# A change to a kernel

A Trainium2 kernel in raw Bass. Each change is traced through the code before it is run; then its result is given, and at the end why.

## The inputs

From the reference program:

~~~python
kernel_name = 'mk_conv_preact_d4_conv_nhwc96_04ac01'
~~~

The reference program's inputs, by name, type and shape:

~~~text
x: float32 [8, 64, 64, 96]
L0_conv_in_proj_w: float32 [384, 96]
L0_conv_conv_w: float32 [192, 1, 3, 3]
L0_conv_conv_b: float32 [192]
L0_conv_x_proj_w: float32 [152, 192]
L0_conv_dt_projs_w: float32 [768, 6]
L0_conv_A_logs: float32 [768, 16]
L0_conv_Ds: float32 [768]
L0_conv_dt_projs_bias: float32 [768]
L0_conv_norm_w: float32 [192]
L0_conv_norm_b: float32 [192]
L0_conv_out_proj_w: float32 [96, 192]
L1_conv_in_proj_w: float32 [384, 96]
L1_conv_conv_w: float32 [192, 1, 3, 3]
L1_conv_conv_b: float32 [192]
L1_conv_x_proj_weight: float32 [4, 38, 192]
L1_conv_dt_projs_weight: float32 [4, 192, 6]
L1_conv_dt_projs_bias: float32 [4, 192]
L1_conv_A_logs: float32 [768, 16]
L1_conv_Ds: float32 [768]
L1_conv_direction_Bs: float32 [4, 16]
L1_conv_pf_w1: float32 [32, 2]
L1_conv_pf_b1: float32 [32]
L1_conv_pf_w2: float32 [4, 32]
L1_conv_pf_b2: float32 [4]
L1_conv_ln_g: float32 [192]
L1_conv_ln_b: float32 [192]
L1_conv_out_proj_w: float32 [96, 192]
L2_conv_in_proj_w: float32 [384, 96]
L2_conv_conv_w: float32 [192, 1, 3, 3]
L2_conv_conv_b: float32 [192]
L2_conv_x_proj_weight: float32 [4, 38, 192]
L2_conv_dt_projs_weight: float32 [4, 192, 6]
L2_conv_dt_projs_bias: float32 [4, 192]
L2_conv_A_logs: float32 [768, 16]
L2_conv_Ds: float32 [768]
L2_conv_ln_gamma: float32 [192]
L2_conv_ln_beta: float32 [192]
L2_conv_out_proj_w: float32 [96, 192]
L3_conv_in_proj_w: float32 [384, 96]
L3_conv_conv_w: float32 [192, 1, 3, 3]
L3_conv_conv_b: float32 [192]
L3_conv_x_proj_weight: float32 [4, 38, 192]
L3_conv_dt_projs_weight: float32 [4, 192, 6]
L3_conv_dt_projs_bias: float32 [4, 192]
L3_conv_A_logs: float32 [768, 16]
L3_conv_Ds: float32 [768]
L3_conv_ln_gamma: float32 [192]
L3_conv_ln_beta: float32 [192]
L3_conv_out_proj_w: float32 [96, 192]
~~~

## The kernel

This version passes the check below. Parts that the changes do not touch are left out, as marked.

~~~python
from contextlib import ExitStack
import numpy as np
import concourse.bass as bass
from concourse import mybir
ALU = mybir.AluOpType
ACT = mybir.ActivationFunctionType
AX_X = mybir.AxisListType.X
F32 = mybir.dt.float32
F32R = mybir.dt.float32r
U32 = mybir.dt.uint32
P = 128
HH = WW = 64
L = HH * WW
DM = 96
DI = 192
DB = DI - P
K = 4
N = 16
R = 6
XD = R + 2 * N
G8 = P // N
UN = DI // G8
UA = P // G8
CH = 1024
NC = L // CH
SL = 512
NS = L // SL
BLK = L // P
RDA = 4
RH = 8
LEAD = 5
Z_AT = (6, 16)
ACT_STEPS = {6: [("soft", 0, 0)], 8: [("split", 2)], 9: [("soft", 0, 1)], 10: [("soft", 0, 2)], 11: [("soft", 0, 3)],
             12: [("soft", 0, 4)], 16: [("soft", 1, 0)], 17: [("soft", 1, 1)], 18: [("soft", 1, 2), ("split", 0)],
             19: [("soft", 1, 3)], 20: [("split", 1)], 21: [("soft", 1, 4)]}
REST_AT, DU_B_AT, OUT_A_AT = (10, 21), 6, 22
POOL_STEPS = {7: [("split", 2)], 10: [("soft", 0, 0)], 12: [("soft", 0, 1)], 14: [("soft", 0, 2)], 15: [("split", 0)],
              18: [("split", 1)], 22: [("soft", 1, 0)], 25: [("soft", 1, 1)]}
CREDIT = 32
PADW = WW + 2
LAYERS = [
# ... lines 42 to 46 left out
def unit_place(t):
    if t < UA:
        return True, t % 4, t // 4
    return False, (t - UA) % 2, (t - UA) // 2
def by_columns(ap):
    return ap.rearrange("p (h w) -> p w h", w=WW)
def span(i, n):
    return slice(i * n, (i + 1) * n) if isinstance(i, int) else bass.ds(i * n, n)
def by_order(spec):
    d = spec["dirs"]
    return list(range(K)) if d[0] == "g" else [d.index(kind) for kind in ("n", "rn", "w", "rw")]
def build(nc, B, layers, t_in, out):
    ctx = ExitStack()
    with ctx:
        def sb(name, shape, dt=F32):
            return ctx.enter_context(nc.sbuf_tensor(name, shape, dt))
        def sem(name):
            return ctx.enter_context(nc.semaphore(name))
        def dram(name, shape):
            return nc.dram_tensor(name, shape, F32, kind="Internal").ap()
# ... lines 67 to 73 left out
        w_in = sb("w_in", [DM, 2 * DI])
# ... lines 75 to 83 left out
        V_D, V_DTB, V_CB, V_G, V_B, V_DS = 0, 4, 8, 9, 10, 13
# ... lines 85 to 98 left out
        SHARED = 36 * CH
        with nc.sbuf_tensor("split_parts", [P, 12 * CH], F32R) as parts:
            pass
        arena = sb("arena", [P, SHARED])
        at = [0]
        def place(n, start=None):
            if start is not None:
                at[0] = start
            a = arena[:, at[0]:at[0] + n]
            at[0] += n
            return a
# ... lines 110 to 126 left out
        xdt = [place(L), place(L)]
        x_in = place(L)
        xn = place(PADW * PADW)
        xn_img = xn[0:DM, :].rearrange("p (h w) -> p h w", w=PADW)
        xdr = [place(L, 6 * L), place(L)]
        tok_x = place(BLK * DI, 2 * L)
        tok_g = [place(BLK * DI, 0)]
        permA, permB = zip(*[(place(L), place(L)) for _ in range(2)])
        xdt_tab = [place(L), place(L)]
        tok_g.append(place(BLK * DI))
        x_all = place(L, 7 * L)
        xg = place(L, 0)
        gates = place(L, 6 * L), place(L, 8 * L)
        sq = [place(2 * SL, 3 * L), place(2 * SL)]
        rs = [place(SL) for _ in range(3)]
        xout = [place(SL) for _ in range(2)]
        yin = [(place(L, 0), place(L)), (place(L), place(L))]
        tok_o = [place(BLK * DI), place(BLK * DI)]
        ytok = [place(BLK * DI, 0)] + [place(BLK * DI) for _ in range(K - 1)]
        xg_tab = place(L)
        gates_tab = place(L, 0), place(L)
        spread = place(4 * 4 * P, 0)
        cw_rows = place(9 * DI, 2048)
        coords = place(K * L, 4096)
        hid = [place(SL), place(SL)]
        logit = [place(4 * P) for _ in range(3)]
        red = [place(P) for _ in range(3)]
        ps = ctx.enter_context(nc.psum_tensor("banks", [P, 8, 512], F32))
        def bank(i, rows=P, cols=512, row0=0):
            return ps[row0:row0 + rows, i, 0:cols]
        ps_dt = ps[:, 0:2, :].rearrange("p a b -> p (a b)")
        ps_du = [ps[:, 2 + 2 * i:4 + 2 * i, :].rearrange("p a b -> p (a b)") for i in range(2)]
        ps_y = ps[:, 6:8, :].rearrange("p a b -> p (a b)")
        class Count:
            def __init__(self, c, m, k):
                self.c, self.m, self.k = (c, m, k) if not isinstance(c, int) else (None, 0, c * m + k)
            def __add__(self, n):
                return Count(self.c, self.m, self.k + n) if self.c is not None else Count(0, 0, self.k + n)
            def __sub__(self, n):
                return self + -n
            def __mul__(self, n):
                return Count(self.c, self.m * n, self.k * n) if self.c is not None else Count(0, 0, self.k * n)
        class Signal:
            def __init__(self, name, per, credit=CREDIT):
                self.h, self.per, self.credit = sem(name), per, credit
            def at(self, gb, n):
                b, g0 = gb
                n = n if isinstance(n, Count) else Count(0, 0, n)
                v = g0 * self.per + n.k + self.credit
                assert v >= 0
                if n.c is not None:
                    v = n.c * n.m + v
                return v if isinstance(b, int) else b * self.per + v
        CHK = K * NC
        CONV_ENDS = [4 * (i // 3) + (1, 2, 4)[i % 3] for i in range(3 * NS // 2)]
        const_in = sem("const_in")
        const_ok = sem("const_ok")
        wts_in = sem("wts_in")
        wts_ok = sem("wts_ok")
        init_dve = sem("init_dve")
        setup_dve = sem("setup_dve")
        setup_exp = sem("setup_exp")
# ... lines 189 to 191 left out
        x_ld = Signal("x_loaded", 16, 0)
# ... lines 193 to 209 left out
        dt_f = Signal("dt_spread", CHK * UN)
        du_f = Signal("du_spread", CHK * UN)
        ex = Signal("decay_ready", CHK * UN)
        dbu = Signal("dbu_ready", CHK * UN)
        sc = Signal("scanned", CHK * UN)
        ca = Signal("carry_kept", CHK * UN)
        pr = Signal("times_c", CHK * UN)
        yq = Signal("y_summed", CHK * 6)
        ev = Signal("y_out", CHK * 2)
        stA = Signal("yA_stored", CHK * 16, 0)
        stB = Signal("yB_stored", CHK * 16, 0)
        z_pe = Signal("z_ready", CHK * 2)
        z_act = Signal("z_taken", CHK * 2)
        sp_a = Signal("softplus_abs", CHK * 2)
        sp_e = Signal("softplus_exp", CHK * 2)
        sp_w = Signal("softplus_one_plus", CHK * 2)
        sp_l = Signal("softplus_log", CHK * 2)
        sp_r = Signal("softplus_rest", CHK * 2)
        sp_s = Signal("softplus_partial", CHK * 2)
        dt_ok = Signal("dt_ready", CHK * 2)
# ... lines 230 to 235 left out
        zz_pe = Signal("gate_summed", 3 * NS // 2)
        zz_act = Signal("gate_ready", 2 * NS)
        mu_pe = Signal("mean_ready", NS)
        yc = Signal("y_centred", NS)
        sq_act = Signal("squares_ready", NS)
        va_pe = Signal("variance_ready", NS)
        ln_act = Signal("log_variance", NS)
        rs_act = Signal("rstd_ready", NS)
        yn = Signal("y_normed", NS)
        af = Signal("y_affine", NS)
        gt = Signal("y_gated", NS)
        op_pe = Signal("out_projected", NS)
        xo = Signal("x_out", NS)
        xo_st = [Signal(f"x_stored{i}", NS // 2 * 16, 0) for i in range(2)]
        tk_pe = Signal("tokens_turned", BLK // 2)
        tk_cp = Signal("tokens_copied", BLK // 2)
        tk_st = Signal("tokens_stored", 4 * 16, 0)
        tg = [Signal(f"tokens_gathered{i}", K // 2 * BLK * 16, 0) for i in range(2)]
        pm_cpA = Signal("gatheredA_copied", K * NS)
        pm_cpB = Signal("gatheredB_copied", K * NS)
        ga_pe = Signal("gatheredA_turned", K * NS)
        gb_pe = Signal("gatheredB_turned", K * NS)
        yt_ld = [Signal(f"scan_y_loaded{i}", 2 * 32, 0) for i in range(2)]
# ... lines 259 to 270 left out
        def reverse(kind):
            return "r" in kind
        def stored(kind):
            return int("w" in kind)
        def place_of(c, kind):
            return c * -1 + (NC - 1) if reverse(kind) else c
        def x_tiles(tab, k):
            return (xs_one, xs_two)[k % 2 if tab else 0]
        def ln_eps(li, rows=P):
            return vecA[0:rows, 11:12] if layers[li]["eps"] == 1e-6 else vecA[0:rows, 12:13]
        def per_layer():
            for i, spec in enumerate(layers):
                yield i, spec, i * B, spec["dirs"][0] == "g"
        def loaded(eng, li, b, c, k):
            s, one = (ld_mix, (2 + 2 * K) * 16) if mixed[li] else (ld_all, 64)
            alike = sum(q == mixed[li] for q in mixed[:li])
            eng.wait_ge(s[k % 2].h, s[k % 2].at((b, alike * B), Count(c, 2 * one, (k // 2 + 1) * one)))
        def nxt(c, k):
            return (c, k + 1) if k < K - 1 else (c + 1, 0)
        def chunks(eng, body):
            with eng.Fori(0, NC - 1) as c:
                for k in range(K):
                    body(c, k, False)
            for k in range(K):
                body(NC - 1, k, k == K - 1)
        def uno(c, k, t):
            return Count(c, K * UN, k * UN + t)
        def cno(c, k):
            return Count(c, K, k)
        def passed(eng):
            eng.sem_inc(step_done[eng], 1)
        def credit(eng, *signals):
            for s in signals:
                eng.sem_inc(s.h, CREDIT)
        @block.sync
        def _(sp):
            sp.wait_ge(init_dve, 1)
            for dst, src in ((ident[:], t_in["c_ident"]), (spread, t_in["c_spread"]), (gather8[:], t_in["c_gather8"]),
                             (mean192[:], t_in["c_mean192"]), (mean3[:], t_in["c_mean3"]), (order[:], t_in["c_order"])):
                sp.dma_start(dst, src).then_inc(const_in, 16)
            for li, spec, g0, tab in per_layer():
                src_x = t_in["x"] if li == 0 else stream[li - 1]
                dst_x = out if li == len(layers) - 1 else stream[li]
                nm = spec["name"] + "_"
                if li:
                    for i in range(2):
                        sp.wait_ge(xo_st[i].h, xo_st[i].at((0, g0), 0))
                loads = [(w_in[:], t_in[nm + "in_proj_w"]),
                         (cw_rows[0:DM, :], t_in[nm + "conv_w"].unsqueeze(0).broadcast_to([DM, 9 * DI])),
                         (w_dt[0:R, :], t_in[nm + spec["dtw"]]), (a_neg[:], t_in[nm + "A_logs"]),
# ... lines 321 to 325 left out
                for j, k in enumerate(by_order(spec)):
                    for dst, rows in ((w_xpA, slice(0, P)), (w_xpB, slice(P, DI))):
                        loads.append((dst[:, j * XD:(j + 1) * XD], t_in[nm + spec["xproj"]][rows, k * XD:(k + 1) * XD]))
                if tab:
                    loads += [(dir_b[R:R + N, :], t_in[nm + "direction_Bs"]),
                              (coords[0:2, :], t_in["c_coords"]),
                              (pf[0:2, 0:32], t_in[nm + "pf_w1"]), (pf[0:32, 32:33], t_in[nm + "pf_b1"]),
                              (pf[0:32, 36:40], t_in[nm + "pf_w2"]),
                              (pf[:, 40:44], t_in[nm + "pf_b2"].unsqueeze(0).broadcast_to([P, K]))]
                for dst, src in loads:
                    sp.dma_start(dst, src).then_inc(wts_in, 16)
                sp.wait_ge(wts_ok, ready[li])
                with sp.Fori(0, B) as b:
                    gb, tb, nb = (b, g0), (b, 0), (b, g0 - B * sum(is_tab[:li]))
                    ld = ld_mix if mixed[li] else ld_all
                    def load(c, k):
                        par = k % 2
                        sp.wait_ge(z_pe.h, z_pe.at(gb, cno(c, k) * 2))
                        passed(sp)
                        kind = spec["dirs"][k]
                        cols = span(place_of(c, kind), CH)
                        sp.dma_start(rank[0:R, :], xd_d[k, 0:R, cols]).then_inc(ld_r.h, 16)
                        sp.wait_ge(ev.h, ev.at(gb, (cno(c, k) - 1) * 2))
                        passed(sp)
                        sp.wait_ge(pr.h, pr.at(gb, (cno(c, k) - 1) * UN))
                        passed(sp)
                        sp.wait_ge(du_ok.h, du_ok.at(gb, cno(c, k) * 2))
                        passed(sp)
                        src, (xA, xB) = k if tab else stored(kind), x_tiles(tab, k)
                        sp.dma_start(xA, xs_d[src, 0:P, cols]).then_inc(ld[par].h, 16)
                        sp.dma_start(xB[0:DB, :], xs_d[src, P:DI, cols]).then_inc(ld[par].h, 16)
                        for dst, row in ((bt[par], R), (ct[par], R + N)):
                            if mixed[li]:
                                for m in range(K):
                                    alike = reverse(spec["dirs"][m]) == reverse(kind)
                                    src = (xd_d if alike else xr_d)[m, row:row + N, cols].unsqueeze(1).broadcast_to([N, G8 // K, CH])
                                    sp.dma_start(dst[m:P:K, :], src).then_inc(ld[par].h, 16)
                            else:
                                src = xd_d[k, row:row + N, cols].unsqueeze(1).broadcast_to([N, G8, CH])
                                sp.dma_start(dst, src).then_inc(ld[par].h, 16)
                    sp.dma_start(x_in[0:DM, :], src_x[b]).then_inc(x_ld.h, 16)
                    if tab:
                        for q in range(4):
                            blocks = slice(q * BLK // 4, (q + 1) * BLK // 4)
                            sp.wait_ge(tk_cp.h, tk_cp.at(tb, (q + 1) * BLK // 8))
                            sp.dma_start(xtok_d.rearrange("(n p) d -> p n d", p=P)[:, blocks, :],
                                         tok_x.rearrange("p (n d) -> p n d", d=DI)[:, blocks, :]).then_inc(tk_st.h, 16)
                        for k in range(K):
                            sp.wait_ge(pm_dve.h, pm_dve.at(gb, k + 1))
                            sp.wait_ge(pm_act.h, pm_act.at(gb, k + 1))
# ... lines 376 to 403 left out
                    def body(c, k, last):
                        if not last:
                            load(*nxt(c, k))
                        if last:
                            sp.wait_ge(lo_ok.h, lo_ok.at(gb, CHK * 3))
                            passed(sp)
                            sp.dma_start(x_all[0:DM, :], src_x[b]).then_inc(x_again.h, 16)
                        if not tab:
                            return
                        cols = span(c, CH)
                        sp.wait_ge(ev.h, ev.at(gb, cno(c, k) * 2 + 1))
                        passed(sp)
                        sp.dma_start(y_d[k, 0:P, cols], yoA).then_inc(stA.h, 16)
                        sp.wait_ge(ev.h, ev.at(gb, cno(c, k) * 2 + 2))
                        passed(sp)
                        sp.dma_start(y_d[k, P:DI, cols], yoB[0:DB, :]).then_inc(stB.h, 16)
                    if tab or mixed[li]:
                        load(0, 0)
# ... lines 422 to 424 left out
                    if tab:
                        sp.wait_ge(stA.h, stA.at(tb, CHK * 16))
                        passed(sp)
                        sp.wait_ge(stB.h, stB.at(tb, CHK * 16))
                        passed(sp)
                        for k in range(K):
# ... lines 431 to 433 left out
                            sp.dma_start(yin[k % 2][1][0:DB, :], y_d[k, P:DI, :]).then_inc(yt_ld[k % 2].h, 16)
                        sp.wait_ge(yt_pe.h, yt_pe.at(tb, K * BLK // 2))
                        for k in range(K):
                            if k == 2:
                                for i in range(2, K):
                                    sp.wait_ge(ys_st[i].h, ys_st[i].at(tb, BLK * 16))
                            sp.wait_ge(ys_st[k].h, ys_st[k].at(tb, BLK * 16))
                            sp.dma_start(ytok[k].rearrange("p (n d) -> p n d", d=DI),
                                         ytok_d[k].rearrange("(n p) d -> p n d", p=P)).then_inc(yr_ld.h, 16)
                    for s in range(NS):
                        sp.wait_ge(xo.h, xo.at(gb, s + 1))
                        passed(sp)
                        sp.dma_start(dst_x[b][:, s * SL:(s + 1) * SL], xout[s % 2][0:DM, :]).then_inc(xo_st[s % 2].h, 16)
            for i in range(2):
                sp.wait_ge(xo_st[i].h, xo_st[i].at((0, len(layers) * B), 0))
        @block.tensor
        def _(pe):
            credit(pe, gn_pe, cv_pe, xp_pe, dt_f, du_f, yq, z_pe, zz_pe, mu_pe, va_pe, op_pe,
                   tk_pe, ga_pe, gb_pe, yt_pe, yb_pe)
            pe.wait_ge(const_ok, 1)
            for li, spec, g0, tab in per_layer():
                if tab:
                    pe.wait_ge(wts_in, 16 * counts[li])
                    for i in range(K * NS):
                        if i >= 2:
                            pe.wait_ge(setup_act, i - 1)
                        pe.matmul(bank(i % 2, 32), pf[0:2, 0:32], coords[0:2, i * SL:(i + 1) * SL],
                                  start=True, stop=True).then_inc(setup_pe, 1)
                        pe.wait_ge(setup_act, i + 1)
                        for q in range(4):
                            blk = 4 * i + q
                            mm = pe.matmul(ps[:, 2, 4 * blk:4 * blk + 4], hid[i % 2][0:32, q * P:(q + 1) * P],
                                           pf[0:32, 36:40], start=True, stop=True)
                        mm.then_inc(setup_pe, 1)
                pe.wait_ge(wts_ok, ready[li])
                with pe.Fori(0, B) as b:
                    gb, tb, nb = (b, g0), (b, 0), (b, g0 - B * sum(is_tab[:li]))
                    for i in range(2):
                        pe.wait_ge(gn_dve.h, gn_dve.at(gb, (9, 12)[i]))
                        pe.matmul(ps[0:DM, i, 0:1], mean3[:], gn_v[:, 3 * i:3 * i + 1], start=True, stop=True).then_inc(gn_pe.h, 1)
                    pe.wait_ge(gn_dve.h, gn_dve.at(gb, 13))
                    rows = SL // WW
                    def conv(i, outs):
                        if i >= 4:
                            pe.wait_ge(cv_act.h, cv_act.at(gb, CONV_ENDS[i - 4]))
                        for tap in range(9):
                            dy, dx = divmod(tap, 3)
                            for p0, m, d0, s in outs:
                                mm = pe.matmul(bank(i % 4, m, SL, p0), w_conv[:, tap * DI + d0:tap * DI + d0 + m],
                                               xn_img[:, s * rows + dy:s * rows + dy + rows, dx:dx + WW],
                                               start=tap == 0, stop=tap == 8)
                        mm.then_inc(cv_pe.h, 1)
                    def xproj(o, s, A, B):
                        i = o * NS + s
                        if i >= 4:
                            pe.wait_ge(xp_dve.h, xp_dve.at(gb, 2 * (i - 3)))
                        out_rows, w = bank(4 + i % 4, 2 * XD), slice(2 * o * XD, 2 * (o + 1) * XD)
                        pe.matmul(out_rows, w_xpA[:, w], A, start=True, stop=False)
                        pe.matmul(out_rows, w_xpB[:, w], B, start=False, stop=True).then_inc(xp_pe.h, 2)
                    def xproj_rows(pair):
                        pe.wait_ge(cv_act.h, cv_act.at(gb, CONV_ENDS[3 * pair + 2]))
                        for s in (2 * pair, 2 * pair + 1):
                            cols = slice(s * SL, (s + 1) * SL)
                            xproj(0, s, xcA[:, cols], xcB[0:DB, cols])
                    def to_tokens(pair):
                        pe.wait_ge(cv_act.h, cv_act.at(gb, CONV_ENDS[3 * pair + 2]))
                        per = BLK // NS
                        for i in range(pair * per, (pair + 1) * per):
                            if i >= 4:
                                pe.wait_ge(tk_cp.h, tk_cp.at(tb, i - 3))
                            for q in range(2):
                                blk = 2 * i + q
                                pe.transpose(ps[:, 4 + i % 4, q * DI:q * DI + P], xcA[:, blk * P:(blk + 1) * P], ident[:])
                                mm = pe.transpose(ps[:, 4 + i % 4, q * DI + P:(q + 1) * DI], xcB[0:DB, blk * P:(blk + 1) * P],
                                                  ident[0:DB, 0:DB])
                            mm.then_inc(tk_pe.h, 1)
                    for pair in range(NS // 2):
                        s = 2 * pair
# ... lines 512 to 524 left out
                    for k in range(K if tab else 0):
# ... lines 526 to 528 left out
                        for m in range(NS):
# ... lines 530 to 536 left out
                            for q in range(4):
                                blk = 4 * m + q
                                mm = pe.transpose(ps[:, m % 2, q * P:(q + 1) * P], tok_g[k % 2][:, blk * DI:blk * DI + P], ident[:])
                            mm.then_inc(ga_pe.h, 1)
                            passed(pe)
                            for q in range(4):
                                blk = 4 * m + q
                                mm = pe.transpose(ps[0:DB, 2 + m % 2, q * P:(q + 1) * P],
                                                  tok_g[k % 2][:, blk * DI + P:(blk + 1) * DI], ident[:])
                            mm.then_inc(gb_pe.h, 1)
                        a, bb = permA[k % 2], permB[k % 2]
                        pe.wait_ge(pm_dve.h, pm_dve.at(gb, k + 1))
                        pe.wait_ge(pm_act.h, pm_act.at(gb, k + 1))
                        for s in range(NS):
# ... lines 551 to 555 left out
                            pe.matmul(o, w_xpB[:, k * XD:(k + 1) * XD], bb[0:DB, s * SL:(s + 1) * SL],
                                      start=False, stop=True).then_inc(xp_pe.h, 1)
                    pe.wait_ge(xp_dve.h, xp_dve.at(gb, K * NS))
                    def z(c, k, half, spread_so_far):
                        if half == 0:
                            pe.wait_ge(ld_r.h, ld_r.at(gb, (cno(c, k) + 1) * 16))
                        d0, m = (0, P) if half == 0 else (P, DB)
                        pe.wait_ge(ex.h, ex.at(gb, spread_so_far))
                        for h in range(2):
                            mm = pe.matmul(ps_dt[0:m, h * SL:(h + 1) * SL], w_dt[:, k * DI + d0:k * DI + d0 + m],
                                           rank[:, h * SL:(h + 1) * SL], start=True, stop=True)
                        mm.then_inc(z_pe.h, 1)
                    def spread_rows(dst, tile, par, group, part):
                        for h in range(2):
                            for j, src in enumerate((hi[tile][par], lo[tile][par])):
                                v = (group * 4 + part) * P
                                mm = pe.matmul(dst[:, h * SL:(h + 1) * SL], spread_r[:, v:v + P],
                                               src[:, h * SL:(h + 1) * SL], start=j == 0, stop=j == 1)
                        return mm
                    def unit(c, k, t, z_before=None):
# ... lines 576 to 581 left out
                        for what in ("dt", "du") if z_before is None else ("du", "dt"):
# ... lines 583 to 587 left out
                            else:
                                pe.wait_ge(sc.h, sc.at(gb, u - 1))
                                spread_rows(ps_du[t % 2], "duA" if first else "mixB", k % 2,
                                            rg if first else 2 + rg, part).then_inc(du_f.h, 1)
                    def quad(c, k, m):
                        pe.wait_ge(pr.h, pr.at(gb, uno(c, k, 4 * m + 4)))
                        if m == 0:
                            pe.wait_ge(ev.h, ev.at(gb, cno(c, k) * 2))
                        if m == 4:
                            pe.wait_ge(ev.h, ev.at(gb, cno(c, k) * 2 + 1))
                        for h in range(2):
                            for t in range(4 * m, 4 * m + 4):
                                _, rg, part = unit_place(t)
                                mm = pe.matmul(ps_y[32 * rg:32 * rg + 32, h * SL:(h + 1) * SL],
                                               gather8[:, part * 32:(part + 1) * 32],
                                               state[t % RH][:, h * SL:(h + 1) * SL], start=part == 0, stop=part == 3)
                        mm.then_inc(yq.h, 1)
                    def body(c, k, last):
                        for t in range(LEAD, UN if last else UN + LEAD):
# ... lines 607 to 626 left out
                    if tab:
                        for i in range(K * BLK // 2):
# ... lines 629 to 635 left out
                            for q in range(2):
                                blk = 2 * m + q
                                pe.transpose(ps[:, i % 4, q * DI:q * DI + P], yin[k % 2][0][:, blk * P:(blk + 1) * P], ident[:])
                                mm = pe.transpose(ps[:, i % 4, q * DI + P:(q + 1) * DI],
                                                  yin[k % 2][1][0:DB, blk * P:(blk + 1) * P], ident[0:DB, 0:DB])
                            mm.then_inc(yt_pe.h, 1)
                        pe.wait_ge(yt_act.h, yt_act.at(tb, K * BLK // 2))
                        pe.wait_ge(yr_ad.h, yr_ad.at(tb, 3))
                        for i in range(2 * NS):
# ... lines 645 to 648 left out
                            for q in range(4):
                                blk = 4 * m + q
                                c0, w = (0, P) if half == 0 else (P, DB)
                                mm = pe.transpose(ps[0:w, i % 4, q * P:(q + 1) * P],
                                                  ytok[0][:, blk * DI + c0:blk * DI + c0 + w], ident[:])
                            mm.then_inc(yb_pe.h, 1)
                        pe.wait_ge(yb_cp.h, yb_cp.at(tb, 2 * NS))
                    pe.wait_ge(xg_ok.h, xg_ok.at(gb, 1))
                    pe.wait_ge(ex.h, ex.at(gb, CHK * UN))
                    xg_now = xg_tab if tab else xg
                    for i in range(3 * NS // 2):
                        pair, j = divmod(i, 3)
                        if i >= 2:
                            pe.wait_ge(zz_act.h, zz_act.at(gb, CONV_ENDS[i - 2]))
                        s = 2 * pair + (j == 1)
                        for p0, m, d0, q in ([(0, P, DI, s)] if j < 2 else [(0, DB, DI + P, s), (DB, DB, DI + P, s + 1)]):
                            mm = pe.matmul(bank(i % 2, m, SL, p0), w_in[:, d0:d0 + m], xg_now[0:DM, q * SL:(q + 1) * SL],
                                           start=True, stop=True)
                        mm.then_inc(zz_pe.h, 1)
                    pe.wait_ge(ev.h, ev.at(gb, CHK * 2))
                    pe.wait_ge(sc.h, sc.at(gb, CHK * UN))
                    for s in range(NS + 3):
                        if s < NS:
                            if s >= 2:
                                pe.wait_ge(yc.h, yc.at(gb, s - 1))
                            cols = slice(s * SL, (s + 1) * SL)
                            pe.matmul(bank(6 + s % 2), mean192[:], y_sum[0][:, cols], start=True, stop=False)
                            pe.matmul(bank(6 + s % 2), mean192[0:DB, :], y_sum[1][0:DB, cols],
                                      start=False, stop=True).then_inc(mu_pe.h, 1)
                        v = s - 1
                        if 0 <= v < NS:
                            pe.wait_ge(sq_act.h, sq_act.at(gb, v + 1))
                            if v >= 2:
                                pe.wait_ge(ln_act.h, ln_act.at(gb, v - 1))
                            pe.matmul(bank(2 + v % 2), mean192[:], sq[v % 2][:, 0:SL], start=True, stop=False)
                            pe.matmul(bank(2 + v % 2), mean192[0:DB, :], sq[v % 2][0:DB, SL:2 * SL],
                                      start=False, stop=True).then_inc(va_pe.h, 1)
                        o = s - 3
                        if 0 <= o < NS:
                            pe.wait_ge(gt.h, gt.at(gb, o + 1))
                            if o >= 2:
                                pe.wait_ge(xo.h, xo.at(gb, o - 1))
                            cols = slice(o * SL, (o + 1) * SL)
                            pe.matmul(bank(4 + o % 2, DM), w_outA[:], y_sum[0][:, cols], start=True, stop=False)
                            pe.matmul(bank(4 + o % 2, DM), w_outB[:], y_sum[1][0:DB, cols],
                                      start=False, stop=True).then_inc(op_pe.h, 1)
                    pe.wait_ge(xo.h, xo.at(gb, NS))
        @block.scalar
        def _(act):
            credit(act, gn_act, cv_act, pm_act, pm_cpB, ys0, ex, ca, z_act, sp_a, sp_e, sp_w, sp_l, hi_ok,
                   zz_act, sq_act, ln_act, rs_act, af, yt_act)
            for li, spec, g0, tab in per_layer():
                act.wait_ge(wts_in, 16 * counts[li])
                act.activation(a_neg[:], a_neg[:], ACT.Exp).then_inc(setup_exp, 1)
                if tab:
                    for i in range(K * NS):
                        act.wait_ge(setup_pe, 2 * i + 1)
                        if i >= 2:
                            act.wait_ge(setup_pe, 2 * (i - 1))
                        act.activation(hid[i % 2][0:32, :], bank(i % 2, 32), ACT.Gelu, bias=pf[0:32, 32:33]).then_inc(setup_act, 1)
                    act.wait_ge(setup_dve, 3)
                    act.activation(logit[1], logit[1], ACT.Exp).then_inc(setup_exp, 1)
                act.wait_ge(wts_ok, ready[li])
                with act.Fori(0, B) as b:
# ... lines 713 to 746 left out
                    def decays(c, k, t):
                        u = uno(c, k, t)
                        act.wait_ge(dt_f.h, dt_f.at(gb, u + 1))
                        act.wait_ge(sc.h, sc.at(gb, u - RDA + 1))
                        act.activation(decay[(t) % RDA], ps_dt, ACT.Exp,
                                       scale=a_neg[:, k * UN + t:k * UN + t + 1]).then_inc(ex.h, 1)
                    def keep(c, k, t):
                        act.wait_ge(sc.h, sc.at(gb, uno(c, k, t) + 1))
                        end = 0 if reverse(spec["dirs"][k]) else CH - 1
                        act.activation(carry[:, k * UN + t:k * UN + t + 1], state[t % RH][:, end:end + 1],
                                       ACT.Copy).then_inc(ca.h, 1)
# ... lines 758 to 781 left out
                    def split(c, k, i):
                        s = (dt_ok, du_ok, du_ok)[i]
                        act.wait_ge(s.h, s.at(gb, cno(c, k) * 2 + (1, 1, 2)[i]))
                        act.activation(hi[("dtA", "duA", "mixB")[i]][k % 2], (rz[0], az[0], rz[1])[i], ACT.Copy).then_inc(hi_ok.h, 1)
# ... lines 786 to 820 left out
                    if tab:
# ... lines 822 to 830 left out
                            ins.then_inc(yt_act.h, 1)
                        act.wait_ge(yb_cp.h, yb_cp.at(tb, 2 * NS))
                    act.wait_ge(pr.h, pr.at(gb, CHK * UN))
                    for i in range(3 * NS // 2):
                        act.wait_ge(zz_pe.h, zz_pe.at(gb, i + 1))
                        pair, j = divmod(i, 3)
                        zA, zB = gates_tab if tab else gates
                        for p0, m, dst, s in ([(0, P, zA, 2 * pair + j)] if j < 2 else
                                              [(q * DB, DB, zB, 2 * pair + q) for q in range(2)]):
                            act.activation(dst[0:m, s * SL:(s + 1) * SL], bank(i % 2, m, SL, p0), ACT.Silu).then_inc(zz_act.h, 1)
                    act.preload_act_table_set("natural_log_exp_and_others")
                    for s in range(NS + 2):
                        if s < NS:
                            act.wait_ge(yc.h, yc.at(gb, s + 1))
                            if s >= 2:
                                act.wait_ge(va_pe.h, va_pe.at(gb, s - 1))
                            cols = slice(s * SL, (s + 1) * SL)
                            act.activation(sq[s % 2][:, 0:SL], y_sum[0][:, cols], ACT.Square)
                            act.activation(sq[s % 2][0:DB, SL:2 * SL], y_sum[1][0:DB, cols], ACT.Square).then_inc(sq_act.h, 1)
                        v = s - 1
                        if 0 <= v < NS:
                            act.wait_ge(va_pe.h, va_pe.at(gb, v + 1))
                            if v >= 3:
                                act.wait_ge(yn.h, yn.at(gb, v - 2))
                            act.activation(rs[v % 3], bank(2 + v % 2), ACT.Ln, bias=ln_eps(li)).then_inc(ln_act.h, 1)
                            act.wait_ge(ln_act.h, ln_act.at(gb, v + 1))
                            act.activation(rs[v % 3], rs[v % 3], ACT.Exp, scale=-0.5).then_inc(rs_act.h, 1)
# ... lines 858 to 866 left out
        def _(dve):
# ... lines 868 to 877 left out
            for li, spec, g0, tab in per_layer():
                dve.wait_ge(wts_in, 16 * counts[li])
                dve.tensor_tensor(w_conv[:].rearrange("p (t d) -> p t d", d=DI),
                                  cw_rows[0:DM, :].rearrange("p (t d) -> p t d", d=DI),
                                  w_in[:, 0:DI].unsqueeze(1).broadcast_to([DM, 9, DI]), ALU.mult).then_inc(wts_ok, 1)
                exps = li + 1 + sum(is_tab[:li])
                dve.wait_ge(setup_exp, exps)
# ... lines 885 to 898 left out
                    dve.tensor_reduce(red[1], lg[1], AX_X, ALU.add).then_inc(setup_dve, 1)
                    dve.wait_ge(setup_dve, 4)
                    dve.reciprocal(red[2], red[1]).then_inc(setup_dve, 1)
                    dve.wait_ge(setup_dve, 5)
                    for k in range(K):
                        dve.tensor_tensor(w_pos[:, k * BLK:(k + 1) * BLK], lg[1][:, k * BLK:(k + 1) * BLK, k],
                                          red[2][:, k * BLK:(k + 1) * BLK], ALU.mult).then_inc(wts_ok, 1)
                with dve.Fori(0, B) as b:
                    gb, tb, nb = (b, g0), (b, 0), (b, g0 - B * sum(is_tab[:li]))
                    dve.wait_ge(x_ld.h, x_ld.at(gb, 16))
                    for s in range(NS):
                        dve.bn_stats(gn_s[:, 6 * s:6 * s + 6], x_in[0:DM, s * SL:(s + 1) * SL]).then_inc(gn_dve.h, 1)
                    dve.wait_ge(gn_dve.h, gn_dve.at(gb, 8))
                    passed(dve)
                    dve.bn_aggr(gn_v[:, 0:2], gn_s[:]).then_inc(gn_dve.h, 1)
                    dve.wait_ge(gn_dve.h, gn_dve.at(gb, 9))
                    dve.wait_ge(gn_pe.h, gn_pe.at(gb, 1))
                    dve.tensor_tensor(gn_v[:, 2:3], gn_v[:, 0:1], ps[0:DM, 0, 0:1], ALU.subtract).then_inc(gn_dve.h, 1)
                    dve.tensor_copy(gn_v[:, 4:5], ps[0:DM, 0, 0:1]).then_inc(gn_dve.h, 1)
# ... lines 918 to 927 left out
                    if tab:
                        for k in range(K):
# ... lines 930 to 933 left out
                            for m in range(NS):
                                dve.wait_ge(ga_pe.h, ga_pe.at(tb, k * NS + m + 1))
                                dve.tensor_copy(permA[k % 2][:, m * SL:(m + 1) * SL], bank(m % 2)).then_inc(pm_cpA.h, 1)
                            dve.wait_ge(pm_cpA.h, pm_cpA.at(tb, (k + 1) * NS))
                            dve.sem_inc(pm_dve.h, 1)
# ... lines 939 to 959 left out
                    def unit(c, k, t):
# ... lines 961 to 970 left out
                        dve.tensor_tensor_scan(state[t % RH][:, way], decay[t % RDA][:, way], ps_du[t % 2][:, way], carry[:, col:col + 1],
                                               ALU.mult, ALU.add).then_inc(sc.h, 1)
                    def out_y(c, k, half):
                        n, m, kind = cno(c, k), (P, DB)[half], spec["dirs"][k]
# ... lines 975 to 987 left out
                    def rest(c, k, half):
                        n, m = cno(c, k) * 2 + half, (P, DB)[half]
                        dve.wait_ge(sp_w.h, sp_w.at(gb, n + 1))
                        dve.scalar_tensor_tensor(az[half][0:m, :], wz[0:m, :], -1.0, az[half][0:m, :], ALU.add, ALU.subtract).then_inc(sp_r.h, 1)
                    def du_b(c, k):
                        dve.wait_ge(dt_ok.h, dt_ok.at(gb, cno(c, k) * 2 + 2))
                        loaded(dve, li, b, c, k)
                        dve.tensor_tensor(rz[1][DB:P, :], rz[1][0:DB, :], x_tiles(tab, k)[1][0:DB, :], ALU.mult).then_inc(du_ok.h, 1)
                    def norm_again(dst):
                        dve.wait_ge(x_again.h, x_again.at(gb, 16))
                        dve.wait_ge(du_f.h, du_f.at(gb, (CHK - 1) * UN))
                        dve.tensor_scalar(dst[0:DM, :], x_all[0:DM, :], gn_v[:, 4:5], gn_v[:, 7:8],
                                          ALU.subtract, ALU.mult).then_inc(xg_ok.h, 1)
                    def body(c, k, last):
                        for t in range(LEAD, UN if last else UN + LEAD):
# ... lines 1003 to 1013 left out
                            if t == OUT_A_AT:
                                out_y(c, k, 0)
                            if last and t == 16 and not tab:
                                norm_again(xg)
                        out_y(c, k, 1)
                    rest(0, 0, 0)
                    rest(0, 0, 1)
                    for t in range(LEAD):
                        unit(0, 0, t)
                    chunks(dve, body)
                    if tab:
                        dve.wait_ge(yr_ld.h, yr_ld.at(tb, K * 16))
                        norm_again(xg_tab)
                        dve.tensor_tensor(ytok[0], ytok[0], ytok[1], ALU.add).then_inc(yr_ad.h, 1)
                        dve.tensor_tensor(ytok[2], ytok[2], ytok[3], ALU.add).then_inc(yr_ad.h, 1)
                        dve.wait_ge(yr_ad.h, yr_ad.at(tb, 2))
                        dve.tensor_tensor(ytok[0], ytok[0], ytok[2], ALU.add).then_inc(yr_ad.h, 1)
                        dve.wait_ge(yr_ad.h, yr_ad.at(tb, 3))
                        for i in range(2 * NS):
                            m, half = divmod(i, 2)
                            w = (P, DB)[half]
                            dve.wait_ge(yb_pe.h, yb_pe.at(tb, i + 1))
                            dve.tensor_copy(y_sum[half][0:w, m * SL:(m + 1) * SL], bank(i % 4, w)).then_inc(yb_cp.h, 1)
                    dve.wait_ge(ev.h, ev.at(gb, CHK * 2))
                    for s in range(NS + 4):
                        if s < NS:
                            dve.wait_ge(mu_pe.h, mu_pe.at(gb, s + 1))
                            cols = slice(s * SL, (s + 1) * SL)
                            for m, yy in ((P, y_sum[0]), (DB, y_sum[1])):
                                ins = dve.tensor_tensor(yy[0:m, cols], yy[0:m, cols], bank(6 + s % 2, m), ALU.subtract)
                            ins.then_inc(yc.h, 1)
                        v = s - 2
# ... lines 1046 to 1052 left out
                        if 0 <= o < NS:
                            dve.wait_ge(op_pe.h, op_pe.at(gb, o + 1))
                            dve.wait_ge(xo_st[o % 2].h, xo_st[o % 2].at(gb, o // 2 * 16))
                            dve.tensor_tensor(xout[o % 2][0:DM, :], x_all[0:DM, o * SL:(o + 1) * SL], bank(4 + o % 2, DM), ALU.add).then_inc(xo.h, 1)
        @block.gpsimd
        def _(pool):
            credit(pool, xz, pr, sp_s, dt_ok, du_ok, lo_ok, gt)
            pool.wait_ge(const_in, 96)
            for li, spec, g0, tab in per_layer():
                pool.wait_ge(wts_ok, ready[li])
                with pool.Fori(0, B) as b:
# ... lines 1064 to 1079 left out
                    def unit(c, k, t):
                        pool.wait_ge(ca.h, ca.at(gb, uno(c, k, t) + 1))
                        pool.tensor_tensor(state[t % RH], state[t % RH], ct[k % 2], ALU.mult).then_inc(pr.h, 1)
                    def soft(c, k, half, step):
                        m, n = (P, DB)[half], cno(c, k) * 2 + half
# ... lines 1085 to 1095 left out
                    def split(c, k, i):
                        tile = ("dtA", "duA", "mixB")[i]
                        pool.wait_ge(hi_ok.h, hi_ok.at(gb, cno(c, k) * 3 + i + 1))
                        pool.tensor_tensor(lo[tile][k % 2], (rz[0], az[0], rz[1])[i], hi[tile][k % 2].bitcast(F32),
                                           ALU.subtract).then_inc(lo_ok.h, 1)
                    def body(c, k, last):
                        for t in range(LEAD, UN if last else UN + LEAD):
                            if t < UN:
                                unit(c, k, t)
                            else:
                                unit(*nxt(c, k), t - UN)
                            for what, *args in POOL_STEPS.get(t, ()):
                                if args == [2]:
                                    split(c, k, 2)
                                elif not last:
                                    (soft if what == "soft" else split)(*nxt(c, k), *args)
# ... lines 1112 to 1128 left out
                    for s in range(NS):
                        pool.wait_ge(af.h, af.at(gb, s + 1))
                        pool.wait_ge(zz_act.h, zz_act.at(gb, 2 * NS))
                        cols = slice(s * SL, (s + 1) * SL)
                        for m, yy, zz in zip((P, DB), y_sum, gates_tab if tab else gates):
# ... lines 1134 to 1197 left out
def kernel(**inputs):
# ... lines 1199 to 1202 left out
    for name, a in {**{n: laid_out(n, v) for n, v in inputs.items()}, **constants()}.items():
        arrays["in_" + name] = a
        t_in[name] = nc.dram_tensor("in_" + name, a.shape, mybir.dt.from_np(a.dtype), kind="ExternalInput").ap()
    B = arrays["in_x"].shape[0]
    out = nc.dram_tensor("out_x", [B, DM, L], F32, kind="ExternalOutput").ap()
# ... lines 1208 to 1211 left out
~~~

## The check

Each version is built for the chip and then run in the instruction-level simulator with its race detector on. The run must end, and the outputs must be finite and agree with the reference within bounds. A version can fail by a data race, a semaphore race, a deadlock, NaN or inf, wrong values, a read of memory that it has not written, or a refusal by the build. The simulator fills memory that was never written with NaN and refuses most reads of bytes that still belong to an earlier tile.

## Change 1, to the kernel above

~~~diff
--- before.py
+++ after.py
@@ -136,15 +136,15 @@
         tok_g.append(place(BLK * DI))
         x_all = place(L, 7 * L)
         xg = place(L, 0)
-        gates = place(L, 6 * L), place(L, 8 * L)
+        gates = place(L), place(L)
         sq = [place(2 * SL, 3 * L), place(2 * SL)]
         rs = [place(SL) for _ in range(3)]
         xout = [place(SL) for _ in range(2)]
         yin = [(place(L, 0), place(L)), (place(L), place(L))]
         tok_o = [place(BLK * DI), place(BLK * DI)]
         ytok = [place(BLK * DI, 0)] + [place(BLK * DI) for _ in range(K - 1)]
+        gates_tab = place(L, 0), place(L)
         xg_tab = place(L)
-        gates_tab = place(L, 0), place(L)
         spread = place(4 * 4 * P, 0)
         cw_rows = place(9 * DI, 2048)
         coords = place(K * L, 4096)
@@ -176,7 +176,7 @@
                 assert v >= 0
                 if n.c is not None:
                     v = n.c * n.m + v
-                return v if isinstance(b, int) else b * self.per + v
+                return b * self.per + v
         CHK = K * NC
         CONV_ENDS = [4 * (i // 3) + (1, 2, 4)[i % 3] for i in range(3 * NS // 2)]
         const_in = sem("const_in")
@@ -216,8 +216,8 @@
         pr = Signal("times_c", CHK * UN)
         yq = Signal("y_summed", CHK * 6)
         ev = Signal("y_out", CHK * 2)
-        stA = Signal("yA_stored", CHK * 16, 0)
-        stB = Signal("yB_stored", CHK * 16, 0)
+        stA = Signal("yA_stored", CHK * 16)
+        stB = Signal("yB_stored", CHK * 16)
         z_pe = Signal("z_ready", CHK * 2)
         z_act = Signal("z_taken", CHK * 2)
         sp_a = Signal("softplus_abs", CHK * 2)
@@ -246,7 +246,7 @@
         gt = Signal("y_gated", NS)
         op_pe = Signal("out_projected", NS)
         xo = Signal("x_out", NS)
-        xo_st = [Signal(f"x_stored{i}", NS // 2 * 16, 0) for i in range(2)]
+        xo_st = [Signal(f"x_stored{i}", NS // 2 * 16) for i in range(2)]
         tk_pe = Signal("tokens_turned", BLK // 2)
         tk_cp = Signal("tokens_copied", BLK // 2)
         tk_st = Signal("tokens_stored", 4 * 16, 0)
@@ -304,6 +304,7 @@
                 eng.sem_inc(s.h, CREDIT)
         @block.sync
         def _(sp):
+            credit(sp, *xo_st, stA, stB)
             sp.wait_ge(init_dve, 1)
             for dst, src in ((ident[:], t_in["c_ident"]), (spread, t_in["c_spread"]), (gather8[:], t_in["c_gather8"]),
                              (mean192[:], t_in["c_mean192"]), (mean3[:], t_in["c_mean3"]), (order[:], t_in["c_order"])):
@@ -335,7 +336,9 @@
                 for dst, src in loads:
                     sp.dma_start(dst, src).then_inc(wts_in, 16)
                 sp.wait_ge(wts_ok, ready[li])
-                with sp.Fori(0, B) as b:
+                def x_of(b):
+                    sp.dma_start(x_in[0:DM, :], src_x[b]).then_inc(x_ld.h, 16)
+                def element(b, last_one):
                     gb, tb, nb = (b, g0), (b, 0), (b, g0 - B * sum(is_tab[:li]))
                     ld = ld_mix if mixed[li] else ld_all
                     def load(c, k):
@@ -363,7 +366,6 @@
                             else:
                                 src = xd_d[k, row:row + N, cols].unsqueeze(1).broadcast_to([N, G8, CH])
                                 sp.dma_start(dst, src).then_inc(ld[par].h, 16)
-                    sp.dma_start(x_in[0:DM, :], src_x[b]).then_inc(x_ld.h, 16)
                     if tab:
                         for q in range(4):
                             blocks = slice(q * BLK // 4, (q + 1) * BLK // 4)
@@ -440,10 +442,19 @@
                             sp.wait_ge(ys_st[k].h, ys_st[k].at(tb, BLK * 16))
                             sp.dma_start(ytok[k].rearrange("p (n d) -> p n d", d=DI),
                                          ytok_d[k].rearrange("(n p) d -> p n d", p=P)).then_inc(yr_ld.h, 16)
+                    if not last_one:
+                        sp.wait_ge(pr.h, pr.at(gb, CHK * UN))
+                        passed(sp)
+                        x_of(b + 1)
                     for s in range(NS):
                         sp.wait_ge(xo.h, xo.at(gb, s + 1))
                         passed(sp)
                         sp.dma_start(dst_x[b][:, s * SL:(s + 1) * SL], xout[s % 2][0:DM, :]).then_inc(xo_st[s % 2].h, 16)
+                x_of(0)
+                if B > 1:
+                    with sp.Fori(0, B - 1) as b:
+                        element(b, False)
+                element(B - 1, True)
             for i in range(2):
                 sp.wait_ge(xo_st[i].h, xo_st[i].at((0, len(layers) * B), 0))
         @block.tensor
@@ -658,11 +669,13 @@
                     xg_now = xg_tab if tab else xg
                     for i in range(3 * NS // 2):
                         pair, j = divmod(i, 3)
-                        if i >= 2:
-                            pe.wait_ge(zz_act.h, zz_act.at(gb, CONV_ENDS[i - 2]))
+                        if i == 2:
+                            pe.wait_ge(sc.h, sc.at(gb, CHK * UN - 1))
+                        if i >= 4:
+                            pe.wait_ge(zz_act.h, zz_act.at(gb, CONV_ENDS[i - 4]))
                         s = 2 * pair + (j == 1)
                         for p0, m, d0, q in ([(0, P, DI, s)] if j < 2 else [(0, DB, DI + P, s), (DB, DB, DI + P, s + 1)]):
-                            mm = pe.matmul(bank(i % 2, m, SL, p0), w_in[:, d0:d0 + m], xg_now[0:DM, q * SL:(q + 1) * SL],
+                            mm = pe.matmul(bank(i % 4, m, SL, p0), w_in[:, d0:d0 + m], xg_now[0:DM, q * SL:(q + 1) * SL],
                                            start=True, stop=True)
                         mm.then_inc(zz_pe.h, 1)
                     pe.wait_ge(ev.h, ev.at(gb, CHK * 2))
@@ -677,6 +690,8 @@
                                       start=False, stop=True).then_inc(mu_pe.h, 1)
                         v = s - 1
                         if 0 <= v < NS:
+                            if v == 0:
+                                pe.wait_ge(zz_act.h, zz_act.at(gb, 2 * NS))
                             pe.wait_ge(sq_act.h, sq_act.at(gb, v + 1))
                             if v >= 2:
                                 pe.wait_ge(ln_act.h, ln_act.at(gb, v - 1))
@@ -837,7 +852,7 @@
                         zA, zB = gates_tab if tab else gates
                         for p0, m, dst, s in ([(0, P, zA, 2 * pair + j)] if j < 2 else
                                               [(q * DB, DB, zB, 2 * pair + q) for q in range(2)]):
-                            act.activation(dst[0:m, s * SL:(s + 1) * SL], bank(i % 2, m, SL, p0), ACT.Silu).then_inc(zz_act.h, 1)
+                            act.activation(dst[0:m, s * SL:(s + 1) * SL], bank(i % 4, m, SL, p0), ACT.Silu).then_inc(zz_act.h, 1)
                     act.preload_act_table_set("natural_log_exp_and_others")
                     for s in range(NS + 2):
                         if s < NS:
@@ -905,6 +920,8 @@
                                           red[2][:, k * BLK:(k + 1) * BLK], ALU.mult).then_inc(wts_ok, 1)
                 with dve.Fori(0, B) as b:
                     gb, tb, nb = (b, g0), (b, 0), (b, g0 - B * sum(is_tab[:li]))
+                    for i in range(2):
+                        dve.wait_ge(xo_st[i].h, xo_st[i].at(gb, 0))
                     dve.wait_ge(x_ld.h, x_ld.at(gb, 16))
                     for s in range(NS):
                         dve.bn_stats(gn_s[:, 6 * s:6 * s + 6], x_in[0:DM, s * SL:(s + 1) * SL]).then_inc(gn_dve.h, 1)
@@ -1023,12 +1040,12 @@
                     chunks(dve, body)
                     if tab:
                         dve.wait_ge(yr_ld.h, yr_ld.at(tb, K * 16))
-                        norm_again(xg_tab)
                         dve.tensor_tensor(ytok[0], ytok[0], ytok[1], ALU.add).then_inc(yr_ad.h, 1)
                         dve.tensor_tensor(ytok[2], ytok[2], ytok[3], ALU.add).then_inc(yr_ad.h, 1)
                         dve.wait_ge(yr_ad.h, yr_ad.at(tb, 2))
                         dve.tensor_tensor(ytok[0], ytok[0], ytok[2], ALU.add).then_inc(yr_ad.h, 1)
                         dve.wait_ge(yr_ad.h, yr_ad.at(tb, 3))
+                        norm_again(xg_tab)
                         for i in range(2 * NS):
                             m, half = divmod(i, 2)
                             w = (P, DB)[half]
~~~

### Trace

1. Diff in order.
- `gates` moves to follow `xg`; `gates_tab` and `xg_tab` swap order (arena).
- `Signal.at` adds `b * self.per` for an integer `b` too.
- `stA`, `stB`, `xo_st` take the credit of 32, given by `credit(sp, ...)`.
- The sync body becomes `x_of` and `element`, with element B-1 peeled; `x_in` for b+1 is loaded after `pr`.
- Gate matmuls and `Silu` reads use banks 0 to 3, with new waits on `sc` and `zz_act`.
- The variance part waits `zz_act` at `v == 0`.
- Vector waits `xo_st` at each element start.
- `norm_again(xg_tab)` moves behind the third `ytok` add.

2. Addresses, with L = 4096 columns. `xg = place(L, 0)` is 0..L, so `gates` become L..2L and 2L..3L (before: 6L..7L, 8L..9L). `sq` starts explicitly at 3L, ends at 3.5L; `rs` ends at 3.875L; `xout` ends at 4.125L. `ytok` tiles are 1.5L each: 0, 1.5L, 3L, 4.5L, ending at 6L. `gates_tab` stays 0..2L. `xg_tab` was 6L..7L and is now 2L..3L. No arena growth: the end is still at most 9L. The start of `xdt`, hence of `x_in`, is in left-out lines; both moved buffers vacate 6L..7L, which fits `x_in` being there.

3. Are the new `gates` over live scan data? `split_parts` holds 12*CH = 3L and is released before `arena`, so 0..3L appears to carry the hi and lo parts; the placing lines are left out. Their last reader is `spread_rows` on the tensor engine. Scalar writes `gates` only past `pr` at CHK*UN = 16*24 = 384. Each `pr` follows `ca`, that follows `sc`, and a scan consumes both `ps_du` and a decay made from `ps_dt`. Count 384 therefore lies behind every spread. The gate matmuls also sit behind the last `quad` in program order, and the Trainium skill (TensorE) says matmuls complete in that order. `xg` at 0..L is not overlapped.

4. Is `xg_tab` at 2L..3L over `ytok[1]` (1.5L..3L)? `ytok[1]` is read by the first add, and `dve.wait_ge(yr_ad.h, yr_ad.at(tb, 3))` now precedes `norm_again(xg_tab)`. `ytok[2]` starts at 3L, `ytok[0]` ends at 1.5L. `yin[1][0]`, also 2L..3L, was released by the `yt_pe` wait before the `ytok` loads. Tensor reads `xg_tab` after `xg_ok`; before that wait tensor's `yb` work needs `yt_act`, `yr_ad` 3 and `yb_cp`, and vector's `yb_cp` copies stand behind `norm_again`, which waits only for `x_again` and `du_f`; none of these needs tensor's work behind its `xg_ok` wait, so no cycle. The writes of `gates_tab` follow `yb_cp` 16, the end of all reads of `ytok[0]`. These bytes are clean.

5. Signal arithmetic. Old calls with integer `b` all printed as `(0, ...)`, where `b * per` is 0: unchanged. For the peeled element B-1, g0 = 0, `pr.at` gives (B-1)*384 + 384 + 32, correct. Inside the chunk loop `n.c` is a register expression, so the sum becomes integer plus expression. Printed code adds in the other direction only; whether the reverse form is supported is builder behaviour, a small refusal risk. `b + 1` as an index is like the other printed expressions.

6. Credits. `xo_st[i]` gains 4*16 = 64 per element. The final wait is 64*layers*B + 32, reached after credit plus all stores. Layer starts wait g0*64 + 32. For the first element vector waits 32, met by the credit, which precedes any store on sync. Within an element, before `xout[0]` is reused at o = 2 vector waits 32+16, so two stores on the same semaphore are not in flight together: no partial-count ambiguity, the hazard the Trainium skill (DMA) describes. `stA`/`stB` are read through `.at`; the waits inside `out_y` are left out and would shift by the same 32.

7. Prefetch. `x_of(0)` issues +16, then element b issues the next +16 after `pr` of element b. Vector waits 16*(b+1). The printed reader of `x_in`, `bn_stats`, and whatever normalises it lie long before `pr` 384 of that element, so the overwrite is ordered behind them. Elements 0..B-2 prefetch 1..B-1; the peeled one does not. With B = 1 the loop is skipped. Per layer there are B increments, matching `per` 16. `src_x` of a later layer is complete through the `xo_st` waits before the weights.

8. What else could live at 6L..7L at that time? The old non-tab `gates[0]` was there, written behind the same `pr` plus `zz_pe`. The latter also implied that all `quad` reads of `state` were done, whereas the prefetch has `pr` only. Could `state` be at 6L? The placing lines are left out. `x_all` at 7L..8L was already loadable once `lo_ok` completed, suggesting softplus tiles there; tiles released by `pr` such as `ct` suit 6L, but this stays unproven. For the tab layer, `tok_o` (5.5L..7L) is read by stores that `ys_st` waits close before the `ytok` loads, hence before `x_of(b + 1)`. `ytok` ends at 6L. `sq`, `rs`, `xout` and `x_all` are clear of it.

9. Loss of an implied wait: `x_ld` formerly came after sync had seen `xo` 8. Vector itself wrote the last `xo` in order and now waits both `xo_st`, so stores from `xout` are finished before later statistics. Tensor ends on `xo` 8. Scalar and pool start lines are left out; the scalar work fed by `gn_dve` would inherit the vector wait. Pool's `xz` wait cannot be checked.

10. Banks. Gate i = 0,1 use banks 0,1, that is `ps_dt`, behind `ex` 384. i = 2,3 use banks 2,3 = `ps_du[0]`. Its last unit is t = 22 (t = 23 uses `ps_du[1]`), whose scan brings `sc` to 383; `sc.at(gb, CHK * UN - 1)` is exactly that. In the tab layer `yt_act` and `yb_cp` had emptied banks 0..3. i = 4 waits CONV_ENDS[0] = 1, i = 6 waits CONV_ENDS[2] = 4 (both halves), i = 11 waits CONV_ENDS[7] = 10, after reader 7. Scalar reads the same `i % 4`.

11. Variance reuses banks 2,3: at v = 0 it waits `zz_act` 16, all sixteen gate reads. Scalar reaches 16 without needing variance or squares, and every gate matmul was issued earlier, so no deadlock. Mean uses 6,7 behind `ev`; projection uses 4,5 behind `sc` 384. The next element's conv on 0..3 follows `xo` 8, which implies the last `Ln` read.

12. Weighing: every printed hazard closes. The riskiest new access is the `x_in` prefetch beside the tail; `sp.wait_ge(pr.h, pr.at(gb, CHK * UN))` closes it for element-b uses, with the vacated 6L..7L. Residual risks are a race through unseen placement or pool's start wait, and integer plus expression at build. The forecast is a pass.

Verdict before the run: it passes the check (chance of passing: 79 in 100).

### Result

The version passed the check.

## Why change 1 passed

A near version failed with a data race:

~~~text
RaceCondition: Single-core race (core 0)
WRITE(arena) without proper synchronization with prior op READ(arena) that updates x_stored1 to 64, but this WRITE only waited on x_stored1 >= 48. The prior op is SDMA packets on HWDGE queue of SP (qSPDynamicHW) engines 0,1,2,3,4,5,6,7,8,9,10,11,12,13,14,15 (#128 on engine 0).
Prior Instruction I-485 :  SP DMACopy out=[dt.float32@stream0_set:R[SP_tmp_483][[4096, 96], [1, 512]], R64[SP_bcreg1_lo:SP_bcreg1_hi]] in=[dt.float32@arena_set+16384:[[36864, 96], [1, 512]], R64[SP_bcreg1_lo:SP_bcreg1_hi]] queue=qSPDynamicHW mode=Copy oob_is_err=True cce_op=AluOpType.bypass single_packet=False ant_dge_precooked=True  update:S[x_stored1]+=16
[cut]
~~~

From that version to this one:

~~~diff
--- before.py
+++ after.py
@@ -217,6 +217,6 @@
         yq = Signal("y_summed", CHK * 6)
         ev = Signal("y_out", CHK * 2)
-        stA = Signal("yA_stored", CHK * 16, 0)
-        stB = Signal("yB_stored", CHK * 16, 0)
+        stA = Signal("yA_stored", CHK * 16)
+        stB = Signal("yB_stored", CHK * 16)
         z_pe = Signal("z_ready", CHK * 2)
         z_act = Signal("z_taken", CHK * 2)
@@ -247,5 +247,5 @@
         op_pe = Signal("out_projected", NS)
         xo = Signal("x_out", NS)
-        xo_st = [Signal(f"x_stored{i}", NS // 2 * 16, 0) for i in range(2)]
+        xo_st = [Signal(f"x_stored{i}", NS // 2 * 16) for i in range(2)]
         tk_pe = Signal("tokens_turned", BLK // 2)
         tk_cp = Signal("tokens_copied", BLK // 2)
@@ -305,4 +305,5 @@
         @block.sync
         def _(sp):
+            credit(sp, *xo_st, stA, stB)
             sp.wait_ge(init_dve, 1)
             for dst, src in ((ident[:], t_in["c_ident"]), (spread, t_in["c_spread"]), (gather8[:], t_in["c_gather8"]),
@@ -920,4 +921,6 @@
                 with dve.Fori(0, B) as b:
                     gb, tb, nb = (b, g0), (b, 0), (b, g0 - B * sum(is_tab[:li]))
+                    for i in range(2):
+                        dve.wait_ge(xo_st[i].h, xo_st[i].at(gb, 0))
                     dve.wait_ge(x_ld.h, x_ld.at(gb, 16))
                     for s in range(NS):
~~~

The easiest place to break was the early `x_of(b + 1)`. In the passing kernel `x_in` was loaded at the next element's start, behind the eight stores from `xout` on the same SP queue. The Trainium skill on DMA says that when a later descriptor of one engine's queue completes, earlier ones have finished reading. Both transfers span 96 partitions, so each uses 16 engines, and vector's `x_ld` wait therefore implied that `xout` had been read.

With the load issued before the stores, `x_ld` says nothing about them. The near version shows this. Its read is at `arena_set+16384`, which is 4L, the start of `xout[1]`. It raises `x_stored1` to 64, the fourth store (s = 7). The write had waited only for 48, the value of `xo_st[o % 2].at(gb, o // 2 * 16)` at o = 7. The part of the message that is printed does not name the writer; it is likely early work of the next element on those bytes.

This version adds `dve.wait_ge(xo_st[i].h, xo_st[i].at(gb, 0))` for both semaphores. For the second element that is 64 + 32 = 96: the `credit` plus all four stores. The deciding rule comes from the message and the skill's completion rule.

On a chip. No chip run of this version is shown, and a pass in the simulator leaves that open.

The trace in hindsight. The forecast was right. Step 9 decided it: it saw the implied ordering lost and closed it with vector's wait on both `xo_st`. It credited the old order to sync having "seen `xo` 8"; that alone shows only that `xout` was written, and the later load on the same queue is what covered the reads. Step 12 ranked the `x_in` prefetch highest, while the near run failed on the store's read. Steps 2, 3, 8 and 9 rested partly on left-out placing or start lines. The pass settles for the checker the integer-plus-expression doubt of step 5, the unseen placement at 6L..7L and pool's start wait.

To carry over. When a load is moved ahead of stores on the same DMA queue, check whether its completion semaphore was what told later writers that those stores had read their source, and look for a wait on the stores' own semaphore at its full count.
